# A change to a kernel

A Trainium2 kernel in Tile. Each change is traced through the code before it is run; then its result is given, and at the end why.

## The inputs

From the reference program:

~~~python
kernel_name = 'mk_xattn_ffn_d1_seqx_r2_e051e2'
~~~

The reference program's inputs, by name, type and shape:

~~~text
x: float32 [8, 224, 1024]
ctx_2048: float32 [8, 750, 1024]
itok_BxS_0_1023: int32 [8, 224]
L0_xattn_W_kvc: float32 [1024, 256]
L0_xattn_W_dq: float32 [1024, 384]
L0_xattn_W_uq: float32 [384, 2048]
L0_xattn_W_qr: float32 [384, 1024]
L0_xattn_W_uk: float32 [256, 2048]
L0_xattn_W_kr: float32 [256, 64]
L0_xattn_W_uv: float32 [256, 2048]
L0_xattn_W_o: float32 [2048, 1024]
L0_ffn_weight: float32 [1024, 1024]
L0_ffn_bias: float32 [1024]
~~~

## The kernel

This version passes the check below. Parts that the changes do not touch are left out, as marked.

~~~python
from contextlib import ExitStack
import numpy as np
import concourse.bass as bass
import concourse.tile as tile
from concourse import mybir
from concourse.masks import make_identity
from concourse._compat import with_exitstack
FP = mybir.dt.float32
FR = mybir.dt.float32r
I32 = mybir.dt.int32
U32 = mybir.dt.uint32
AF = mybir.ActivationFunctionType
ALU = mybir.AluOpType
AX = mybir.AxisListType
PSUM = bass.MemoryType.PSUM
B, LQ, LK, D = 8, 224, 750, 1024
H, HD, KVC, QC, R = 16, 128, 256, 384, 64
NTOK = B * LQ
# ... lines 19 to 25 stand in the diff
HQ = GQ // 2
NS = 128
GB = LQ // GQ
SG = 8
NST = NTOK // (GQ * SG)
TROWS = LK + 2 * 8 + 1
MEANROW = LK + 2 * LOOK
SMAX = LK - 1 + LOOK
BLK = 2 * LQ
# ... lines 35 to 44 stand in the diff
NB = NTOK // BLK
NEG = -1e30
LATER = mybir.DependencyInfo(mybir.DependencyClass.NoSync, mybir.DependencyReason.DATA)
EPS = 1e-5
SCALE = float(np.float32(1.0) / np.sqrt(HD + R).astype(np.float32))
@with_exitstack
def tile_window_mla_binary_ffn(
# ... lines 52 to 57 stand in the diff
    w_kvc: bass.AP,
    w_kr: bass.AP,
    w_dq: bass.AP,
    w_uq: bass.AP,
    w_qr: bass.AP,
    w_ukT: bass.AP,
    w_uv: bass.AP,
    w_o: bass.AP,
    w_f: bass.AP,
# ... lines 67 to 73 stand in the diff
):
    nc = tc.nc
    def cast(ap):
        return ap.bitcast(FP)
    def split(hi, lo, src, eng=nc.vector, after=None):
        a = nc.scalar.activation(hi, src, AF.Copy)
        with tc.issue_after(after) if after else ExitStack():
            b = eng.tensor_tensor(lo, src, cast(hi), ALU.subtract)
        return a.ins, b.ins
    def mm3(ps, ah, al, bh, bl, start, stop):
        nc.tensor.matmul(out=ps, lhsT=ah, rhs=bh, start=start, stop=False)
        nc.tensor.matmul(out=ps, lhsT=ah, rhs=bl, start=False, stop=False)
        nc.tensor.matmul(out=ps, lhsT=al, rhs=bh, start=False, stop=stop)
# ... lines 87 to 94 stand in the diff
    qn_d = [dram.tile([H, 128, 2, n * SG * GQ], FP, name=f"qn{s}") for s, n in blocks]
    qr_d = [dram.tile([H * 32, 2, BLK], FP, name=f"qr{n}") for n in range(NB)]
# ... lines 97 to 109 stand in the diff
    epst = const.tile([128, 1], FP, name="epst")
    nc.vector.memset(epst, EPS)
    rest = ctx.enter_context(ExitStack())
    wap = pool(rest, "wa", side="right")
    stgp = pool(rest, "stg", bufs=5, side="right")
    def weights():
        return wap.tile([128, 2, 4096], FR, name="wa", tag="wa")
    def stage():
        return stgp.tile([128, 1024], FR, name="stg", tag="stg")
    def load_weights(dst, src, n, lo=nc.vector):
        for c in range(0, n, 1024):
            raw = cast(stage())
            nc.sync.dma_start(out=raw, in_=src[:, bass.ds(c, 1024)])
            split(dst[0][:, bass.ds(c, 1024)], dst[1][:, bass.ds(c, 1024)], raw, lo)
            yield
    def pieces(t0, m):
        for i, (s, n) in enumerate(blocks):
            lo, hi = max(t0, s * SG * GQ), min(t0 + m, (s + n) * SG * GQ)
            if lo < hi:
                yield i, lo, hi
    def load_qn(i, h):
        n = blocks[i][1] * SG * GQ
# ... lines 132 to 152 stand in the diff
    with ExitStack() as p01:
        xq = pool(p01, "xq")
        uqp = pool(p01, "uqp")
        tpp = pool(p01, "tpp", bufs=2, space=PSUM)
        dqt = weights()
        dq = [dqt[:, i, 0 : NCK * QC] for i in range(2)]
        uq = [uqp.tile([128, 3 * H * HD], FR, name=f"uq{i}") for i in range(2)]
# ... lines 160 to 175 stand in the diff
            ks = pool(p0, "ks", bufs=2)
            kps = pool(p0, "kps", bufs=3, space=PSUM)
            fps = pool(p0, "fps", bufs=3, space=PSUM)
            wk = [kc.tile([128, NCK, KVC + R], FR, name=f"wk{i}") for i in range(2)]
            warm = fps.tile([128, 128], FP, name="warm", tag="f")
            for _ in range(8):
                nc.tensor.matmul(out=warm, lhsT=ones, rhs=ones, start=True, stop=True)
            wkr = kc.tile([128, 2, 96], FP, name="wkr")
            nc.sync.dma_start(out=wkr[:, :, 0:R], in_=w_kr)
            nc.sync.dma_start(out=wkr[:, :, R:], in_=w_kr[:, :, 0 : 96 - R])
            wraw = [cast(stage()) for _ in range(2)]
            for k in range(0, NCK, 2):
                nc.sync.dma_start(out=wraw[k // 4][:, bass.ds(k % 4 * KVC, 2 * KVC)], in_=w_kvc[:, bass.ds(k * KVC, 2 * KVC)])
# ... lines 189 to 195 stand in the diff
                for c in range(4):
                    nc.tensor.transpose(tp[:, c, :], part[:, bass.ts(c, 128)], ident)
                nc.vector.tensor_copy(wTs[i], tp)
            for k, part, wT in zip(range(0, NCK, 2), parts, wTs):
                k2 = slice(k, k + 2)
                split(wk[0][:, k2, 0:KVC], wk[1][:, k2, 0:KVC], part.rearrange("p (k c) -> p k c", c=KVC), nc.gpsimd)
                fold = fps.tile([128, 2, 96], FP, name="fold", tag="f")
                for j in range(2):
                    for c in range(2):
                        nc.tensor.matmul(
                            out=fold[:, j, :], lhsT=wT[:, 2 * j + c, :], rhs=wkr[:, c, :], start=c == 0, stop=c == 1
                        )
                split(wk[0][:, k2, KVC:], wk[1][:, k2, KVC:], fold[:, :, 0:R])
# ... lines 209 to 219 stand in the diff
                yield from load_weights(uq, w_uq, 3 * H * HD)
                segs = kc.tile([NS, NTOK // GQ], I32, name="segs")
                nc.sync.dma_start(out=segs, in_=seg_slot)
                segf = kc.tile([NS, NTOK // GQ], FP, name="segf")
                nc.vector.tensor_scalar(segf, segs, 0.0, float(SMAX), ALU.max, ALU.min)
                nc.vector.tensor_scalar(idx, segf, cslot[:, 0:1], cslot[:, 1:2], ALU.mult, ALU.add)
                yield
                nc.vector.tensor_scalar(segf, segf, cslot[:, 1:2], None, ALU.add)
                low = kc.tile([NS, NTOK // GQ], FP, name="low")
                nc.vector.tensor_scalar(low, segf, float(LOOK), NEG / SCALE, ALU.is_lt, ALU.mult)
                nc.vector.tensor_scalar(segf, segf, float(SMAX), NEG / SCALE, ALU.is_gt, ALU.mult)
                nc.vector.tensor_tensor(negs, low, segf, ALU.add)
                yield
                dd = cslot[:, 3 : 3 + GQ].unsqueeze(1).to_broadcast([NS, LQ // GQ, GQ])
                for b in range(B):
                    sa = kc.tile([NS, LQ], I32, name="sa", bufs=2)
                    nc.sync.dma_start(out=sa, in_=seg_all[:, bass.ts(b, LQ)].to_broadcast([NS, LQ]))
                    tm, m = kc.tile([NS, LQ], FP, name="tm"), kc.tile([NS, LQ], FP, name="m", bufs=2)
                    nc.vector.tensor_scalar(tm, sa, 0.0, None, ALU.is_lt)
                    nc.vector.tensor_scalar(m, sa, float(SMAX), None, ALU.is_gt)
                    nc.vector.tensor_tensor(tm, tm, m, ALU.add)
                    m3 = m.rearrange("p (g q) -> p g q", q=GQ)
                    nc.vector.tensor_scalar(m3, dd, -1.0, cslot[:, 2:3], ALU.mult, ALU.add)
                    nc.vector.tensor_tensor(m, m, tm, ALU.mult)
                    nc.vector.tensor_tensor(m3, m3, dd, ALU.add)
                    nc.sync.dma_start(out=mexp_d[:, bass.ts(b, LQ)], in_=m)
                    yield
            def mean_row(b, kvs):
# ... lines 248 to 263 stand in the diff
                for t in range(NKT):
                    raw = cast(stage())[:, : NCK * KT]
# ... lines 266 to 287 stand in the diff
                nc.gpsimd.tensor_tensor(t1, kr, ropek[:, 0], ALU.mult)
                nc.gpsimd.tensor_tensor(t2[:, :, 0:32], kr[:, :, 32:64], ropek[:, 1, :, 0:32], ALU.mult)
# ... lines 290 to 297 stand in the diff
                pass
            for _ in first:
                pass
        with ExitStack() as p1:
            qw = pool(p1, "qw")
            qs = pool(p1, "qs", bufs=2)
            qps = pool(p1, "qps", bufs=6, space=PSUM)
            qrw = [qw.tile([128, 3 * H * R], FR, name=f"qrw{i}") for i in range(2)]
            ropeq = qw.tile([128, 2, LQ], FP, name="ropeq")
            nc.sync.dma_start(out=ropeq, in_=c_ropeq)
            qr_job = load_weights(qrw, w_qr, 3 * H * R)
            def project(w, width, m, qc):
                ps = qps.tile([128, BLK], FP, name="ps")
                for k in range(3):
                    c = bass.ds(k * width + m * 128, 128)
                    mm3(ps, w[0][:, c], w[1][:, c], qc[0][:, k, :], qc[1][:, k, :], k == 0, k == 2)
                return ps
            def project_rope(n, h4, qc):
                pa = project(qrw, H * R, 2 * h4, qc)
                pb = project(qrw, H * R, 2 * h4 + 1, qc)
                cs, sn = (ropeq[:, i, :].unsqueeze(1).to_broadcast([128, 2, LQ]) for i in range(2))
                ts = [qs.tile([128, 2, LQ], FP, name=f"t{i}", bufs=1) for i in range(4)]
                for t, (p, r) in zip(ts, ((pa, cs), (pb, sn), (pa, sn), (pb, cs))):
                    nc.vector.tensor_tensor(t, p.rearrange("p (b t) -> p b t", b=2), r, ALU.mult)
                st = qs.tile([128, 2, 2, LQ], FP, name="qst")
                nc.gpsimd.tensor_tensor(st[:, 0], ts[0], ts[1], ALU.subtract)
                nc.gpsimd.tensor_tensor(st[:, 1], ts[2], ts[3], ALU.add)
                nc.sync.dma_start(out=qr_d[n][bass.ts(h4, 128)], in_=st.rearrange("p a b t -> p a (b t)"))
            def compress(n, xnT):
                qc = [qw.tile([128, 3, BLK], FR, name=f"qc{i}", bufs=2) for i in range(2)]
                for m in range(3):
                    ps = qps.tile([128, BLK], FP, name="ps")
                    for k in range(NCK):
                        c = bass.ds(k * QC + m * 128, 128)
                        mm3(ps, dq[0][:, c], dq[1][:, c], xnT[0][:, k, :], xnT[1][:, k, :], k == 0, k == NCK - 1)
                    split(qc[0][:, m, :], qc[1][:, m, :], ps)
                    if n == 0:
                        next(mean, None)
                        next(qr_job, None)
                return qc
            qc = compress(0, xnT)
            for n in range(NB):
                if n + 1 < NB:
# ... lines 341 to 347 stand in the diff
                        if n + 2 == NB:
                            ukt = weights()
                            uk = [ukt[:, i, :] for i in range(2)]
                            uk_job = load_weights(uk, w_ukT, H * KVC)
                            kept = []
                            for i in (1, 0):
                                t = xp.tile([128, NCK, BLK], FR, name=f"xnT{i}", tag=f"xnT{i}")
                                t = t.rearrange("p k (i t) -> p k i t", i=2)
                                kept += [t[:, k] for k in range(NCK)]
                    if n == NB - 1 and m < 4:
                        next(uk_job)
                    ps = project(uq, H * HD, m, qc)
                    st = stage()[:, 0 : 2 * BLK].rearrange("p (i t) -> p i t", i=2)
                    w = BLK if n + 1 < NB else LQ
                    split(st[:, 0, :w], st[:, 1, :w], ps[:, :w])
                    if w < BLK:
                        split(kept[m][:, 0, :], kept[m][:, 1, :], ps[:, w:])
                    for i, lo, hi in pieces(n * BLK, w):
                        o = blocks[i][0] * SG * GQ
                        nc.sync.dma_start(
                            out=qn_d[i][m][:, :, lo - o : hi - o], in_=cast(st[:, :, lo - n * BLK : hi - n * BLK])
# ... lines 369 to 374 left out
    pv = ExitStack()
    asm = pool(pv, "asm", bufs=2)
    vpe = pool(pv, "vpe", bufs=2)
    vwin = pool(pv, "vwin", bufs=VWIN)
    pvp = ExitStack()
# ... lines 380 to 405 stand in the diff
            qas[i] = qap.tile([128, 2, H, QB], FP, name="qa")
            for h in range(H):
                qn = kept[h] if i == turns[0] else load_qn(i, h)
                for c in range(2):
                    ps = aps.tile([128, 512], FP, name="b", tag="b")[:, :nt]
                    cols = bass.ds(h * KVC + c * 128, 128)
# ... lines 412 to 428 stand in the diff
            nc.vector.tensor_tensor(
                comp, comp, negs[:, bass.ts(st, SG)].unsqueeze(2).to_broadcast([NS, SG, H]), ALU.add
            )
            cp = apt.tile([128, 128], FP, name="cp", tag="sm")
            nc.tensor.transpose(cp, comp.rearrange("p a h -> p (a h)"), ident)
            yield
            full = [128, 2, HQ, WIN]
            mx = asm.tile(full[:3], FP, name="mx", bufs=1)
            nc.vector.tensor_reduce(mx, slots(cp), AX.X, ALU.max)
            tsc = asm.tile(full, FP, name="tsc", bufs=1)
            nc.vector.tensor_tensor(tsc, slots(cp), mx.unsqueeze(3).to_broadcast(full), ALU.subtract)
            ex = asm.tile(full, FP, name="ex", bufs=1)
            nc.scalar.activation(ex, tsc, AF.Exp, scale=SCALE)
            yield
            sm = asm.tile(full[:3], FP, name="sm", bufs=1)
            nc.vector.tensor_reduce(sm, ex, AX.X, ALU.add)
            nc.vector.reciprocal(sm, sm)
            nc.vector.tensor_tensor(slots(pr), ex, sm.unsqueeze(3).to_broadcast(full), ALU.mult)
            yield
            pp = apt.tile([128, 128], FP, name="pp", tag="sm")
            nc.tensor.transpose(pp, pr, ident)
            pts = asm.tile([NS, 128], FP, name="pts", bufs=1)
            nc.scalar.activation(pts, pp, AF.Copy)
# ... lines 452 to 467 stand in the diff
        wts, qas, gathers = {}, {}, {}
        pending = iter(())
        turns = [len(blocks) - 1] + list(range(len(blocks) - 1))
        groups = [gg for i in turns for gg in range(blocks[i][0] * SG, sum(blocks[i]) * SG)]
        place = {gg: p for p, gg in enumerate(groups)}
        for h, _ in enumerate(absorb(turns[0])):
            if h == H // 2:
                load_qr(groups[0] // GB)
        for i, follow in zip(turns, turns[1:] + [None]):
            s0, ns = blocks[i]
            tok0 = s0 * SG * GQ
            qa = qas.pop(i)
            nxt = iter(()) if follow is None else absorb(follow)
            if follow is None:
                uvt = weights()
                uv = [uvt[:, e, :] for e in range(2)]
                uv_job = load_weights(uv, w_uv, 2 * H * HD)
            done = 1
            next(nxt, None)
            for st in range(s0, s0 + ns):
                comp = asm.tile([NS, SG, H], FP, name="comp")
# ... lines 489 to 497 stand in the diff
                        next(uv_job, None)
                    sp = asp.tile([NS, RUN, H, HQ], FP, name="sp")
                    for e in range(RUN):
# ... lines 501 to 509 stand in the diff
                        done += 1
                pending = softmax(st, comp)
            for _ in nxt:
                pass
    p2r.close()
    pair = ExitStack()
    final = blocks[-1][0] * SG
    outer = ctx.enter_context(ExitStack())
    vps = pool(pvp, "vps", bufs=7, space=PSUM)
    pet = xp.tile([NS, SHARES, H, GQ], FP, name="xnT1", tag="xnT1")
    pts, mxs = {}, {}
    def prepare(gg, after):
        st, g = gg // SG, gg % SG
        if st not in pts:
            pts[st] = vpe.tile([NS, SG, H], FP, name="pt", bufs=2)
# ... lines 525 to 536 stand in the diff
            if after is not None:
                then.enter_context(tc.issue_after(after))
            nc.vector.tensor_tensor(
                pe, pts[st][:, g, :].unsqueeze(2).to_broadcast([NS, H, GQ]),
                mxs[st][:, g, :].unsqueeze(1).to_broadcast([NS, H, GQ]), ALU.mult,
            )
        return win, pe
    def values(gg):
        win, pe = pes.pop(gg)
# ... lines 546 to 552 stand in the diff
    def get_ready(limit, after):
        nonlocal ready
        while ready < min(limit, NTOK // GQ):
            pes[ready] = prepare(ready, after)
            ready += 1
# ... lines 558 to 563 left out
    for i, (s0, ns) in enumerate(blocks):
        tok0, nt = s0 * SG * GQ, ns * SG * GQ
        g0, g1 = s0 * SG, (s0 + ns) * SG
        if i in (0, len(blocks) - 1):
            pair.close()
            ocp = pool(pair, "oc", side="right")
            if i:
                pel = ocp.tile([NS, NTOK // GQ - final - 4, H, GQ], FP, name="pel")
# ... lines 572 to 574 left out
        for gg in range(g0, g1):
            ahead(min(gg + 3, g1))
            if gg in (1, 3, 5, 7):
                next(pending, None)
            op = ops.pop(gg)
            toks = bass.ds(gg * GQ - tok0, GQ)
            _, done = split(oc[0][:, :, :, toks], oc[1][:, :, :, toks], op)
            n = g1 - g0
            get_ready(g0 + min(n + 3, EARLY + 1 + (gg - g0 + 1) * (n + 5 - EARLY) // n), done)
        get_ready(g1 + (4 if g1 == final else EARLY), done)
        ahead(g1 + 3)
        if i + 1 == len(blocks):
            pv.close()
            px.close()
            wrp = pool(outer, "wrp", bufs=2)
            wpa = pool(outer, "wpa")
            oxl = pool(outer, "oxl")
# ... lines 592 to 600 stand in the diff
                i = order[n]
                if i not in ots:
                    ots[i] = values_slot(slots[n])
                heads = slice(k, k + m)
                raw = oxl.tile([128, 4, 128], FP, name="ov", bufs=4)[:, :m]
                for j, lo, hi in pieces(i * 128, 128):
                    o = blocks[j][0] * SG * GQ
                    nc.sync.dma_start(
                        out=raw[:, :, lo - i * 128 : hi - i * 128], in_=ot_d[j][:, heads, lo - o : hi - o]
                    )
                split(ots[i][:, 0, heads], ots[i][:, 1, heads], raw)
# ... lines 612 to 614 left out
        for h in range(H):
            ps = vps.tile([128, 512], FP, name="v", tag="v")[:, :nt]
            for c in range(2):
                cols = bass.ds(c * H * HD + h * HD, HD)
                mm3(ps, uv[0][:, cols], uv[1][:, cols], oc[0][:, c, h, :nt], oc[1][:, c, h, :nt], c == 0, c == 1)
            so = cast(stage())[:, 0:nt]
            nc.scalar.activation(so, ps, AF.Copy)
            nc.sync.dma_start(out=ot_d[i][:, h], in_=so)
            if i + 1 == len(blocks):
                if h % 2 == 1 and len(wo) < WOA:
                    load_wo(wpa, len(wo), done)
# ... lines 626 to 634 left out
    ftp = pool(ctx, "ftp", bufs=2, space=PSUM)
    cps = pool(ctx, "cps", bufs=3, space=PSUM)
    al = wrp.tile([128, D], FP, name="al", bufs=1)
    asum = wrp.tile([128, NCK], FP, name="asum", bufs=1)
    def load_x(i):
        xts[i] = oxr.tile([128, D], FP, name="xt", bufs=2)
# ... lines 641 to 651 left out
    def residual(i):
        add = nc.vector.tensor_tensor(xts[i], pss[i].rearrange("p a b -> p (a b)"), xts[i], ALU.add)
# ... lines 654 to 663 left out
    x1s, xns, xTs = {}, {}, {}
    def fetch(i):
        x1s[i] = (wrp.tile([128, D], FP, name="x1", tag="raw") if i < 2 else fx.tile([128, D], FP, name="x1", bufs=5))
        nc.sync.dma_start(out=x1s[i], in_=x1_d[i])
    def turn(i):
        xn = xns.pop(i)
        if i == 0:
            xT = [early[:, 0, 8 * e : 8 * e + 8] for e in range(2)]
        else:
            xT = [fx.tile([128, NCK, 128], FR, name=f"xT{e}") for e in range(2)]
        for half in range(2):
            tp = ftp.tile([128, 4, 128], FP, name="tp")
            for k in range(4):
                nc.tensor.transpose(tp[:, k, :], xn[half][:, bass.ts(k, 128)], ident)
            rows = slice(half * 4, half * 4 + 4)
            split(xT[0][:, rows], xT[1][:, rows], tp)
        xTs[i] = xT
    for n, i in enumerate(order):
# ... lines 682 to 688 left out
        if n in (4, 5):
            for k in range(4 * n - 16, 4 * n - 12):
                raw = wrp.tile([128, D], FP, name="raw", tag="raw")
                nc.sync.dma_start(out=raw, in_=w_f[k])
                nc.vector.tensor_reduce(asum[:, k : k + 1], raw, AX.X, ALU.add, apply_absolute_value=True)
        if n == 6:
            diag = wrp.tile([128, NCK, 128], FP, name="diag", tag="raw")
            for k in range(NCK):
                nc.vector.tensor_scalar(diag[:, k], ident, asum[:, k : k + 1], None, ALU.mult)
            for hf in range(2):
                tp = ftp.tile([128, 4, 128], FP, name="tp")
                nc.tensor.matmul(out=tp, lhsT=ones, rhs=diag[:, 4 * hf : 4 * hf + 4, :], start=True, stop=True)
                nc.scalar.activation(al[:, bass.ts(hf, 512)], tp.rearrange("p a b -> p (a b)"), AF.Copy, scale=2.0 / D)
        if n == 9:
            for e in range(2):
# ... lines 704 to 710 stand in the diff
            contract(i, k)
    adds = [residual(i) for i in last]
    pc.close()
    with ExitStack() as pf:
        fx = pool(pf, "fx", bufs=2, side="right")
        fw = pool(pf, "fw", side="right")
        sg = [fw.tile([128, D], FR, name=f"sg{k}") for k in range(NCK)]
        for k in range(NCK):
            wr = fw.tile([128, D], FP, name="wr", bufs=4)
            load = nc.sync.dma_start(out=wr, in_=w_fT[k])
            sign = nc.vector.tensor_scalar(sg[k], wr, 0.0, 0.5, ALU.is_ge, ALU.subtract)
            for add in adds:
                tc.add_manual_dep(add.ins, sign.ins.name, LATER, reason="signs first")
        bs = fw.tile([128, D], FP, name="bs")
        nc.sync.dma_start(out=bs, in_=bias.to_broadcast([128, D]))
# ... lines 726 to 736 stand in the diff
            x1 = x1s.pop(i)
            nc.gpsimd.tensor_tensor(x1, x1, bs, ALU.add)
            end = i == NTT - 1
            cuts = [(0, 512), (512, 256), (768, 256)] if end else [(0, 512), (512, 512)]
            y = fx.tile([128, D], FP, name="y", bufs=3)
            for j, (c, n) in enumerate(cuts):
                if j != 1:
                    yp = cps.tile([128, 2, 512], FP, name="ps")
                ps, c = yp[:, j % 2, :n], bass.ds(c, n)
                for k in range(NCK):
                    for e in range(2):
                        nc.tensor.matmul(
                            out=ps, lhsT=xT[e][:, k], rhs=sg[k][:, c],
                            start=k == 0 and e == 0, stop=k == NCK - 1 and e == 1,
                        )
                nc.vector.tensor_tensor(y[:, c], ps, al[:, c], ALU.mult)
                eng = nc.vector if end else nc.gpsimd
                eng.tensor_tensor(y[:, c], y[:, c], x1[:, c], ALU.add)
                nc.sync.dma_start(out=out[bass.ts(i, 128), c], in_=y[:, c])
def _rope_angles(pos):
    half = R // 2
# ... lines 758 to 778 stand in the diff
        w = np.asarray(w)
        return w.reshape(w.shape[0] // 128, 128, w.shape[1]).transpose(1, 0, 2)
    seg = np.asarray(itok_BxS_0_1023).reshape(NTOK // GQ, GQ)
    slot = np.zeros((NS, NTOK // GQ), seg.dtype)
    for a in range(2):
        slot[a * 64 : a * 64 + HQ * WIN] = np.repeat(seg[:, a * HQ : (a + 1) * HQ], WIN, axis=1).T
    ctx = np.asarray(ctx_2048).reshape(B * NKT, KT, NCK, 128).transpose(0, 3, 2, 1)
    uk = np.asarray(L0_xattn_W_uk).reshape(KVC, H, HD).transpose(2, 1, 0)
# ... lines 787 to 792 stand in the diff
        "w_kvc": chunks(L0_xattn_W_kvc).reshape(128, -1),
        "w_kr": chunks(L0_xattn_W_kr),
        "w_dq": chunks(L0_xattn_W_dq).reshape(128, -1),
        "w_uq": chunks(L0_xattn_W_uq).reshape(128, -1),
        "w_qr": chunks(qr).reshape(128, -1),
        "w_ukT": uk.reshape(128, -1),
        "w_uv": chunks(L0_xattn_W_uv).reshape(128, -1),
        "w_o": chunks(L0_xattn_W_o),
        "w_f": np.asarray(L0_ffn_weight).reshape(NCK, 128, D),
        "w_fT": np.asarray(L0_ffn_weight).T.reshape(NCK, 128, D),
        "bias": np.asarray(L0_ffn_bias).reshape(1, D),
    }
    a.update(_constants())
    return {f"in_{k}": np.ascontiguousarray(v) for k, v in a.items()}
def _build(arrays):
    import concourse.bacc as _bacc
    nc = _bacc.Bacc("TRN2", target_bir_lowering=False, num_devices=1)
    args = [
        nc.dram_tensor(k, v.shape, mybir.dt.from_np(v.dtype), kind="ExternalInput").ap() for k, v in arrays.items()
    ]
    args.append(nc.dram_tensor("out_0", (NTOK, D), FP, kind="ExternalOutput").ap())
# ... lines 814 to 816 left out
def kernel(**inputs):
# ... lines 818 to 820 left out
    return r.results[0]["out_0"].reshape(B, LQ, D)
~~~

## The check

Each version is built for the chip and then run in the instruction-level simulator with its race detector on. The run must end, and the outputs must be finite and agree with the reference within bounds. A version can fail by a data race, a semaphore race, a deadlock, NaN or inf, wrong values, a read of memory that it has not written, or a refusal by the build. The simulator fills memory that was never written with NaN and refuses most reads of bytes that still belong to an earlier tile. Tile gives a tile its slot at its first write; tiles of one tag take their slots in the order in which the code first writes them, while other ready work may be reordered; a deadlock over slots is found when the kernel is built. The race detector takes semaphore waits and drains, with what follows from them, as order. Queue order serves between TensorE's matmuls and transposes, except in the row-tile case below; on another engine it does not order a compute instruction's write after an earlier compute instruction's read, whatever the distance. It also counts as data races, when nothing orders them, two engines on one PSUM bank and 32-partition quadrant, reads included; two matmuls from different row tiles of one tiling mode into one bank and quadrant; and two Pool instructions in which different Q7 cores both read or both write the same 16 partitions, the cores being counted from each operand's start partition. A wait on an engine's compute instruction covers its earlier compute instructions. Most reads of SBUF or PSUM bytes last written under another tensor's name are refused, padding included.

## Change 1, to the kernel above

~~~diff
--- before.py
+++ after.py
@@ -19,7 +19,6 @@
 KT, NKT = 125, 6
 NCK = D // 128
 KW = KVC + R
-WW = 3 * 128
 LOOK = 8
 WIN = LOOK + 1
 GQ = 14
@@ -35,10 +34,10 @@
 TQ = 112
 QB = 3 * SG * GQ
 NTT = NTOK // 128
-AWIN = 8
+AWIN = 5
 RUN = 4
-AHEAD = 3
-VWIN = 16
+AHEAD = 4
+VWIN = 11
 SHARES = 16
 EARLY = 13
 WOA = 2
@@ -52,6 +51,7 @@
     ctx: ExitStack,
     tc: tile.TileContext,
     x: bass.AP,
+    xT: bass.AP,
     ctxT: bass.AP,
     seg_slot: bass.AP,
     seg_all: bass.AP,
@@ -67,7 +67,6 @@
     w_fT: bass.AP,
     bias: bass.AP,
     c_slot: bass.AP,
-    c_mask: bass.AP,
     c_ropek: bass.AP,
     c_ropeq: bass.AP,
     out: bass.AP,
@@ -87,8 +86,8 @@
     def pool(stack, name, bufs=1, **kw):
         return stack.enter_context(tc.tile_pool(name=name, bufs=bufs, reuse_waits="tile", **kw))
     dram = ctx.enter_context(tc.tile_pool(name="dram", bufs=1, space=bass.MemoryType.DRAM))
-    kvt = [dram.tile([TROWS, KW], FP, name=f"kvt{b}") for b in range(B)]
-    kct = [dram.tile([TROWS, KVC], FP, name=f"kct{b}") for b in range(B)]
+    tables = [[dram.tile([TROWS, KW], FP, name=f"keys{i}_{b}") for i in range(2)] for b in range(B)]
+    spans = [(slice(0, KVC), slice(KVC, KW)), (slice(R, KW), slice(0, R))]
     blocks = []
     for n in (2, 3, 3, 3, 3, 2):
         blocks.append((sum(m for _, m in blocks), n))
@@ -97,13 +96,14 @@
     pt_d = [dram.tile([NS, SG * H], FP, name=f"pt{s}") for s in range(NST)]
     mexp_d = dram.tile([NS, NTOK], FP, name="mexp_d")
     ot_d = [dram.tile([128, H, n * SG * GQ], FP, name=f"ot{s}") for s, n in blocks]
+    st_d = [dram.tile([1, 2, BLK], FP, name=f"st{n}") for n in range(NB)]
     x1_d = [dram.tile([128, D], FP, name=f"x1_{i}") for i in range(NTT)]
     const = pool(ctx, "const")
     ident = const.tile([128, 128], FP, name="ident")
     make_identity(nc, ident)
     ones = const.tile([128, 128], FP, name="ones")
     nc.vector.memset(ones, 1.0)
-    cslot = const.tile([NS, 3 + GQ], FP, name="cslot")
+    cslot = const.tile([NS, 3 + GQ + HQ], FP, name="cslot")
     nc.gpsimd.dma_start(out=cslot, in_=c_slot)
     idx = const.tile([NS, NTOK // GQ], U32, name="idx")
     negs = const.tile([NS, NTOK // GQ], FP, name="negs")
@@ -132,21 +132,26 @@
         qn = stage()[:, 0 : 2 * n].rearrange("p (i t) -> p i t", i=2)
         nc.sync.dma_start(out=cast(qn), in_=qn_d[i][h])
         return qn
-    def layernorm(p, xt, rows, xn=None):
+    def moments(p, xt, rows, mean, rstd):
         stats = p.tile([128, 2, 6], FP, name="stats")
-        for s in range(2):
-            nc.vector.bn_stats(stats[:rows, s, :], xt[:, bass.ts(s, 512)])
+        for e in range(2):
+            nc.vector.bn_stats(stats[:rows, e, :], xt[:, bass.ts(e, 512)])
         mv = p.tile([128, 2], FP, name="mv")
         nc.vector.bn_aggr(mv[:rows], stats[:rows].rearrange("p a b -> p (a b)"))
+        if mean is not None:
+            nc.vector.tensor_copy(mean, mv[:rows, 0:1])
+        nc.scalar.activation(rstd, mv[:rows, 1:2], AF.Sqrt, bias=epst[:rows])
+        nc.vector.reciprocal(rstd, rstd)
+        return mv
+    def layernorm(p, xt, xn=None):
         rstd = p.tile([128, 1], FP, name="rstd")
-        nc.scalar.activation(rstd[:rows], mv[:rows, 1:2], AF.Sqrt, bias=epst[:rows])
-        nc.vector.reciprocal(rstd[:rows], rstd[:rows])
+        mv = moments(p, xt, 128, None, rstd)
         if xn is None:
-            whole = p.tile([rows, D], FP, name="xn")
-            nc.vector.tensor_scalar(whole, xt, mv[:rows, 0:1], rstd[:rows], ALU.subtract, ALU.mult)
+            whole = p.tile([128, D], FP, name="xn")
+            nc.vector.tensor_scalar(whole, xt, mv[:, 0:1], rstd, ALU.subtract, ALU.mult)
             return [whole[:, bass.ts(e, 512)] for e in range(2)]
         for e in range(2):
-            nc.vector.tensor_scalar(xn[e], xt[:, bass.ts(e, 512)], mv[:rows, 0:1], rstd[:rows], ALU.subtract, ALU.mult)
+            nc.vector.tensor_scalar(xn[e], xt[:, bass.ts(e, 512)], mv[:, 0:1], rstd, ALU.subtract, ALU.mult)
         return xn
     px = ctx.enter_context(ExitStack())
     xp = pool(px, "xp")
@@ -160,16 +165,26 @@
         def norm_block(n):
             xnT = [xp.tile([128, NCK, BLK], FR, name=f"xnT{i}", tag=f"xnT{i}") for i in range(2)]
             yield xnT
+            both = xq.tile([TQ, 2, BLK // TQ], FP, name="both")
             for s in range(BLK // TQ):
                 xt = cast(stage())[:TQ]
-                (nc.gpsimd if n else nc.sync).dma_start(out=xt, in_=x[bass.ds(n * BLK + s * TQ, TQ), :])
-                xn = layernorm(xq, xt, TQ)
-                for half in range(2):
-                    tp = tpp.tile([128, 4, TQ], FP, name="tp", tag="tp")
-                    for k in range(4):
-                        nc.tensor.transpose(tp[:, k, :], xn[half][:, bass.ts(k, 128)], ident[:TQ, :TQ])
-                    cols, rows = bass.ts(s, TQ), slice(half * 4, half * 4 + 4)
-                    split(xnT[0][:, rows, cols], xnT[1][:, rows, cols], tp)
+                nc.sync.dma_start(out=xt, in_=x[bass.ds(n * BLK + s * TQ, TQ), :])
+                moments(xq, xt, TQ, both[:, 0, s : s + 1], both[:, 1, s : s + 1])
+                yield
+            nc.sync.dma_start(out=st_d[n][0].rearrange("i (s p) -> p i s", p=TQ), in_=both)
+            mb = xq.tile([128, 2, BLK], FP, name="mb")
+            nc.sync.dma_start(
+                out=mb.rearrange("p i t -> p (i t)"),
+                in_=st_d[n].rearrange("o i t -> o (i t)").to_broadcast([128, 2 * BLK]),
+            )
+            mean, rstd = (mb[:, i, :].unsqueeze(1).to_broadcast([128, 2, BLK]) for i in range(2))
+            for k in range(0, NCK, 2):
+                t = cast(stage())[:, : 2 * BLK]
+                nc.sync.dma_start(out=t, in_=xT[n][:, bass.ds(k * BLK, 2 * BLK)])
+                t = t.rearrange("p (k t) -> p k t", k=2)
+                nc.gpsimd.tensor_tensor(t, t, mean, ALU.subtract)
+                nc.vector.tensor_tensor(t, t, rstd, ALU.mult)
+                split(xnT[0][:, k : k + 2], xnT[1][:, k : k + 2], t)
                 yield
         with ExitStack() as p0:
             kc = pool(p0, "kc")
@@ -189,7 +204,7 @@
             ropek = kc.tile([KT, 2, NKT, R], FP, name="ropek")
             parts = [wraw[k // 4][:, bass.ds(k % 4 * KVC, 2 * KVC)] for k in range(0, NCK, 2)]
             wTs = [kc.tile([128, 4, 128], FP, name=f"wT{i}") for i in range(2)]
-            wT = xq.tile([128, 8, 128], FP, name="xn")
+            wT = xq.tile([128, 8, 128], FP, name="mb")
             wTs += [wT[:, 0:4], wT[:, 4:8]]
             for i, part in enumerate(parts):
                 tp = (tpp if i < 2 else fps).tile([128, 4, 128], FP, name="tp", tag="tp" if i < 2 else "f")
@@ -209,11 +224,10 @@
             zero = kc.tile([LOOK, KW], FP, name="zero")
             nc.vector.memset(zero, 0.0)
             def pads(b):
-                for t in (kvt[b], kct[b]):
-                    w = t.shape[1]
-                    nc.sync.dma_start(out=t[0:LOOK, :], in_=zero[:, :w])
-                    nc.sync.dma_start(out=t[LOOK + LK : MEANROW, :], in_=zero[:, :w])
-                nc.sync.dma_start(out=kvt[b][MEANROW : MEANROW + 1, KVC:], in_=zero[0:1, KVC:])
+                for t, (_, rope) in zip(tables[b], spans):
+                    nc.sync.dma_start(out=t[0:LOOK, :], in_=zero)
+                    nc.sync.dma_start(out=t[LOOK + LK : MEANROW, :], in_=zero)
+                    nc.sync.dma_start(out=t[MEANROW : MEANROW + 1, rope], in_=zero[0:1, 0:R])
             def jobs():
                 nc.sync.dma_start(out=ropek, in_=c_ropek)
                 yield from load_weights(dq, w_dq, NCK * QC)
@@ -248,16 +262,18 @@
                 ksum = xq.tile([KT, KVC], FP, name="ksum")
                 nc.vector.tensor_reduce(ksum, kvs[:, :, 0:KVC].rearrange("p t c -> p c t"), AX.X, ALU.add)
                 yield
-                mp = tpp.tile([128, KVC], FP, name="mp", tag="tp")
-                nc.tensor.matmul(out=mp, lhsT=ones[:KT, :], rhs=ksum, start=True, stop=True)
-                mrow = xq.tile([1, KVC], FP, name="mrow")
-                nc.scalar.activation(mrow, mp[0:1, :], AF.Copy, scale=1.0 / LK)
-                nc.gpsimd.dma_start(out=kvt[b][MEANROW : MEANROW + 1, 0:KVC], in_=mrow)
-                nc.gpsimd.dma_start(out=kct[b][MEANROW : MEANROW + 1, :], in_=mrow)
+                mp = tpp.tile([128, 2], FP, name="mp", tag="tp")
+                for c in range(2):
+                    nc.tensor.matmul(out=mp[:, c : c + 1], lhsT=ksum[:, bass.ts(c, 128)], rhs=ones[:KT, 0:1], start=True, stop=True)
+                mean = xq.tile([128, 2], FP, name="mean")
+                nc.scalar.activation(mean, mp, AF.Copy, scale=1.0 / LK)
+                for t, (kv, _) in zip(tables[b], spans):
+                    nc.gpsimd.dma_start(out=t[MEANROW : MEANROW + 1, kv].rearrange("o (c p) -> p (o c)", p=128), in_=mean)
                 yield
             job = jobs()
             mean = iter(())
             first = norm_block(0)
+            starts = [(b, t) for b in (B - 3, B - 2) for t in (1, 4)] + [(B - 1, t) for t in (0, 2, 3, 4)]
             xnT = next(first)
             for b in range(B):
                 kvs = ks.tile([KT, NKT, KW], FP, name="kvs")
@@ -266,22 +282,23 @@
                     load = nc.sync.dma_start(out=raw, in_=ctxT[b * NKT + t])
                     ch = ks.tile([128, NCK * KT], FR, name="ch")
                     cl = ks.tile([128, NCK * KT], FR, name="cl")
-                    parts = split(ch, cl, raw)
+                    halves = split(ch, cl, raw)
                     ps = kps.tile([KT, KVC + R], FP, name="kvp")
                     for k in range(NCK):
                         c = bass.ts(k, KT)
                         mm3(ps, ch[:, c], cl[:, c], wk[0][:, k, :], wk[1][:, k, :], k == 0, k == NCK - 1)
                     nc.scalar.activation(kvs[:, t, 0 : KVC + R], ps, AF.Copy)
                     with ExitStack() as after:
-                        for ins in (load.ins, *parts):
+                        for ins in (load.ins, *halves):
                             after.enter_context(tc.issue_after(ins))
-                        next(job, None)
+                        if t % 2:
+                            next(job, None)
                         if t == 3:
                             pads(b)
+                        if (b, t) in starts:
+                            next(first)
                     if t == 2:
                         next(mean, None)
-                    if (b, t) in ((B - 2, 1), (B - 2, 4), (B - 1, 1), (B - 1, 3)):
-                        next(first)
                 kr = kvs[:, :, KVC : KVC + R]
                 t1 = ks.tile([KT, NKT, R], FP, name="t1", bufs=1)
                 t2 = ks.tile([KT, NKT, R], FP, name="t2", bufs=1)
@@ -290,8 +307,9 @@
                 nc.gpsimd.tensor_tensor(t2[:, :, 32:64], kr[:, :, 0:32], ropek[:, 1, :, 32:64], ALU.mult)
                 nc.gpsimd.tensor_tensor(kr, t1, t2, ALU.add)
                 keys = slice(LOOK, LOOK + LK)
-                nc.gpsimd.dma_start(out=kvt[b][keys, :].rearrange("(t p) c -> p t c", p=KT), in_=kvs)
-                nc.gpsimd.dma_start(out=kct[b][keys, :].rearrange("(t p) c -> p t c", p=KT), in_=kvs[:, :, 0:KVC])
+                nc.gpsimd.dma_start(out=tables[b][0][keys, :].rearrange("(t p) c -> p t c", p=KT), in_=kvs)
+                for to, at in zip(spans[1], spans[0]):
+                    nc.gpsimd.dma_start(out=tables[b][1][keys, to].rearrange("(t p) c -> p t c", p=KT), in_=kvs[:, :, at])
                 mean = mean_row(b, kvs)
                 next(mean)
             for _ in job:
@@ -341,7 +359,7 @@
                     nxt = norm_block(n + 1)
                     xnT = next(nxt)
                 for m in range(H):
-                    if n + 1 < NB and m % 2 == 0:
+                    if n + 1 < NB:
                         next(nxt, None)
                     if n + 1 < NB and m == 13:
                         qn = compress(n + 1, xnT)
@@ -380,26 +398,20 @@
     apt = pool(pvp, "apt", bufs=1, space=PSUM)
     with ExitStack() as p2:
         awin = pool(p2, "awin")
-        awt = pool(p2, "awt", bufs=5)
+        awt = pool(p2, "awt", bufs=3)
         aps = pool(p2, "aps", bufs=5, space=PSUM)
         asp = pool(p2, "asp", bufs=2, space=PSUM)
-        maskt = awin.tile([64 + GQ, LQ], FP, name="maskt")
-        nc.gpsimd.dma_start(out=maskt[64:], in_=c_mask)
-        wins = [awin.tile([NS, WW], FP, name=f"win{i}") for i in range(AWIN)]
-        for win in wins:
-            nc.gpsimd.memset(win[:, KW + GQ :], 0.0)
-            nc.gpsimd.tensor_copy(win[:, KW : KW + GQ], cslot[:, 3 : 3 + GQ])
+        query = cslot[:, 3 + GQ :].unsqueeze(1).to_broadcast([NS, RUN * H, HQ])
         qrt, qrs = [], {}
         def load_qr(b):
             i = len(qrs) % 2
             if len(qrt) == i:
                 qr = xp.tile([128, NCK, BLK], FR, name=f"xnT{1 - i}", tag=f"xnT{1 - i}")
                 qrt.append(qr.rearrange("p k (e t) -> p (k e) t", e=2))
-                nc.vector.tensor_copy(qrt[i][64 : 64 + GQ], maskt[64:].unsqueeze(1).to_broadcast([GQ, H, LQ]))
             n, off = b * LQ // BLK, b * LQ % BLK
             src = qr_d[n].rearrange("(h r) a t -> r h a t", r=32)
-            for a in range(2):
-                nc.sync.dma_start(out=cast(qrt[i][bass.ds(a * 32, 32)]), in_=src[:, :, a, bass.ds(off, LQ)])
+            for a in range(4):
+                nc.sync.dma_start(out=cast(qrt[i][bass.ds(a * 32, 32)]), in_=src[:, :, a % 2, bass.ds(off, LQ)])
             qrs[b] = cast(qrt[i])
         def absorb(i):
             nt = blocks[i][1] * SG * GQ
@@ -412,17 +424,21 @@
                     mm3(ps, uk[0][:, cols], uk[1][:, cols], qn[:, 0, :], qn[:, 1, :], True, True)
                     nc.scalar.activation(qas[i][:, c, h, :nt], ps, AF.Copy)
                 yield
-        def window(gg):
-            win = wins[place[gg] % AWIN]
-            gathers[place[gg]] = nc.gpsimd.indirect_dma_start(
-                win[:, :KW], None, kvt[gg // GB], bass.IndirectOffsetOnAxis(ap=idx[:, gg : gg + 1], axis=0)
-            )
-            tp = aps.tile([128, 512], FP, name="b", tag="b")[:, :WW]
-            for c in range(3):
-                nc.tensor.transpose(tp[:, bass.ts(c, 128)], win[:, bass.ts(c, 128)], ident)
-            wt = awt.tile([128, 3, NS], FP, name="wt")
-            nc.vector.tensor_copy(wt.rearrange("p c s -> p (c s)"), tp)
-            return wt
+        def windows(gg):
+            win = awin.tile([NS, 2 * KW], FP, name="win", bufs=AWIN)
+            for i in range(2):
+                gathers[place[gg] + i] = nc.gpsimd.indirect_dma_start(
+                    win[:, bass.ts(i, KW)], None, tables[gg // GB][i],
+                    bass.IndirectOffsetOnAxis(ap=idx[:, gg + i : gg + i + 1], axis=0),
+                )
+            wt = awt.tile([128, 5, NS], FP, name="wt")
+            for c, n in ((0, 3), (3, 2)):
+                tp = aps.tile([128, 512], FP, name="b", tag="b")[:, : n * NS]
+                for k in range(n):
+                    nc.tensor.transpose(tp[:, bass.ts(k, NS)], win[:, bass.ts(c + k, 128)], ident)
+                nc.vector.tensor_copy(wt[:, c : c + n].rearrange("p c s -> p (c s)"), tp)
+            for i in range(2):
+                wts[gg + i] = wt, i
         def slots(t):
             return t.rearrange("p (a s) -> p a s", a=2)[:, :, : HQ * WIN].rearrange("p a (q j) -> p a q j", j=WIN)
         def softmax(st, comp):
@@ -452,16 +468,16 @@
             nc.sync.dma_start(out=pt_d[st], in_=pts)
             yield
         def score(sp, gg, qa, tok0):
-            wt = wts.pop(gg)
+            wt, i = wts.pop(gg)
+            rope = bass.ts(i, R)
             for c in range(3):
-                k = 128 if c < 2 else 64 + GQ
                 for a in range(2):
+                    half = bass.ts(a, 64)
                     if c < 2:
-                        q = qa[:, c, :, bass.ds(gg * GQ - tok0 + a * HQ, HQ)]
+                        w, q = wt[:, 3 * i + c, half], qa[:, c, :, bass.ds(gg * GQ - tok0 + a * HQ, HQ)]
                     else:
-                        q = qrs[gg // GB][:k, :, bass.ds(gg % GB * GQ + a * HQ, HQ)]
-                    half = bass.ts(a, 64)
-                    nc.tensor.matmul(out=sp[half], lhsT=wt[:k, c, half], rhs=q, start=c == 0, stop=c == 2)
+                        w, q = wt[rope, 2, half], qrs[gg // GB][rope, :, bass.ds(gg % GB * GQ + a * HQ, HQ)]
+                    nc.tensor.matmul(out=sp[half], lhsT=w, rhs=q, start=c == 0, stop=c == 2)
         pr = asm.tile([128, NS], FP, name="pr", bufs=1)
         nc.gpsimd.memset(pr[:, 63:64], 0.0)
         nc.gpsimd.memset(pr[:, NS - 1 : NS], 1.0)
@@ -489,9 +505,9 @@
                 for g in range(0, SG, RUN):
                     gg = st * SG + g
                     b, p = gg // GB, place[gg]
-                    for n in groups[p : p + RUN + AHEAD]:
+                    for n in groups[p : p + RUN + AHEAD : 2]:
                         if n not in wts:
-                            wts[n] = window(n)
+                            windows(n)
                     if gg % GB == 0 and p + GB < len(groups):
                         load_qr(groups[p + GB] // GB)
                     if follow is None:
@@ -501,9 +517,10 @@
                         score(sp[:, e], gg + e, qa, tok0)
                     for _ in range(2):
                         next(pending, None)
+                    own = asm.tile([NS, RUN * H, HQ], FP, name="own", bufs=1)
+                    nc.vector.tensor_tensor(own, sp.rearrange("p e h q -> p (e h) q"), query, ALU.mult)
                     nc.vector.tensor_reduce(
-                        comp[:, g : g + RUN, :].rearrange("p a h -> p (a h)"),
-                        sp.rearrange("p e h q -> p (e h) q"), AX.X, ALU.max,
+                        comp[:, g : g + RUN, :].rearrange("p a h -> p (a h)"), own, AX.X, ALU.add
                     )
                     while done * ns * SG < H * (gg + RUN - s0 * SG):
                         next(nxt, None)
@@ -525,12 +542,12 @@
             nc.sync.dma_start(out=pts[st].rearrange("p g h -> p (g h)"), in_=pt_d[st])
             mxs[st] = vpe.tile([NS, SG, GQ], FP, name="mx", bufs=2)
             nc.sync.dma_start(out=mxs[st].rearrange("p g q -> p (g q)"), in_=mexp_d[:, bass.ts(st, SG * GQ)])
-        win = vwin.tile([NS, KVC], FP, name="win")
+        win = vwin.tile([NS, KW], FP, name="win")
         with ExitStack() as then:
             if gg < VWIN:
                 then.enter_context(tc.issue_after(gathers[NTOK // GQ - 1 - 24 - 2 * (VWIN - gg)].ins))
             nc.gpsimd.indirect_dma_start(
-                win, None, kct[gg // GB], bass.IndirectOffsetOnAxis(ap=idx[:, gg : gg + 1], axis=0)
+                win, None, tables[gg // GB][1], bass.IndirectOffsetOnAxis(ap=idx[:, gg : gg + 1], axis=0)
             )
         pe = pet[:, gg % SHARES] if gg < final + 4 else pel[:, gg - final - 4]
         with ExitStack() as then:
@@ -546,7 +563,7 @@
         op = vps.tile([128, 512], FP, name="v", tag="v")[:, : 2 * H * GQ]
         op = op.rearrange("p (c h q) -> p c h q", c=2, h=H)
         for c in range(2):
-            nc.tensor.matmul(out=op[:, c], lhsT=win[:, bass.ts(c, 128)], rhs=pe, start=True, stop=True)
+            nc.tensor.matmul(out=op[:, c], lhsT=win[:, bass.ds(R + c * 128, 128)], rhs=pe, start=True, stop=True)
         return op
     ready, made = 0, 0
     pes, ops = {}, {}
@@ -592,9 +609,15 @@
             wo, ots, xts, pss = {}, {}, {}, {}
             def load_wo(p, k, after=None):
                 wo[k] = [p.tile([128, D], FR, name=f"wo{k}_{e}") for e in range(2)]
-                raw = wrp.tile([128, D], FP, name="raw", tag="raw")
-                nc.sync.dma_start(out=raw, in_=w_o[:, k, :])
-                split(wo[k][0], wo[k][1], raw, after=after)
+                if k < WOA or k % 2 == 0:
+                    raw = wrp.tile([128, D], FP, name="raw", tag="raw")
+                    nc.sync.dma_start(out=raw, in_=w_o[:, k, :])
+                    split(wo[k][0], wo[k][1], raw, after=after)
+                    return
+                for c in (slice(0, 512), slice(512, 1024)):
+                    raw = oxl.tile([128, 4, 128], FP, name="ov", bufs=4).rearrange("p h t -> p (h t)")
+                    nc.sync.dma_start(out=raw, in_=w_o[:, k, c])
+                    split(wo[k][0][:, c], wo[k][1][:, c], raw, after=after)
             def values_slot(s):
                 return (oxr if s == 2 else oxl).tile([128, 2, H, 128], FR, name=f"ot{s}", tag=f"ot{s}")
             def load_part(n, k, m):
@@ -704,7 +727,7 @@
                 fetch(e)
     early = values_slot(0)
     for i in range(2):
-        xns[i] = layernorm(wrp, x1s[i], 128, [oxl.tile([128, 512], FP, name="ov", bufs=4) for _ in range(2)])
+        xns[i] = layernorm(wrp, x1s[i], [oxl.tile([128, 512], FP, name="ov", bufs=4) for _ in range(2)])
     turn(0)
     for k in range(H):
         for i in last:
@@ -726,11 +749,11 @@
         with tc.issue_after(sign.ins), tc.issue_after(load.ins):
             turn(1)
             fetch(2)
-            xns[2] = layernorm(fx, x1s[2], 128)
+            xns[2] = layernorm(fx, x1s[2])
         for i in range(NTT):
             if 0 < i < NTT - 2:
                 fetch(i + 2)
-                xns[i + 2] = layernorm(fx, x1s[i + 2], 128)
+                xns[i + 2] = layernorm(fx, x1s[i + 2])
             if 0 < i < NTT - 1:
                 turn(i + 1)
             xT = xTs.pop(i)
@@ -758,21 +781,21 @@
     inv = np.float32(1.0) / np.float32(10000.0) ** (np.arange(half, dtype=np.float32) / np.float32(half))
     return (pos.astype(np.float32)[..., None] * inv.astype(np.float32)).astype(np.float64)
 def _constants():
-    c_slot = np.zeros((NS, 3 + GQ), np.float32)
+    c_slot = np.zeros((NS, 3 + GQ + HQ), np.float32)
     c_slot[:, 1] = MEANROW
     for q in range(GQ):
         p = np.arange(WIN) + q // HQ * 64 + q % HQ * WIN
         c_slot[p, 0] = 1.0
         c_slot[p, 1] = np.arange(WIN)
         c_slot[p, 3 + q] = 1.0
+        c_slot[p, 3 + GQ + q % HQ] = 1.0
     c_slot[NS - 1, 2] = 1.0
-    c_mask = np.where(np.arange(LQ) % GQ == np.arange(GQ)[:, None], 0.0, -(2.0**100)).astype(np.float32)
     ang = _rope_angles(np.arange(LK).reshape(NKT, KT).T)
     c, s = np.cos(ang), np.sin(ang)
     c_ropek = np.stack([np.concatenate([c, c], -1), np.concatenate([-s, s], -1)], 1).astype(np.float32)
     ang = np.tile(_rope_angles(np.arange(LQ)).T, (4, 1))
     c_ropeq = np.stack([np.cos(ang), np.sin(ang)], 1).astype(np.float32)
-    return {"c_slot": c_slot, "c_mask": c_mask, "c_ropek": c_ropek, "c_ropeq": c_ropeq}
+    return {"c_slot": c_slot, "c_ropek": c_ropek, "c_ropeq": c_ropeq}
 def _arrays(x, ctx_2048, itok_BxS_0_1023, L0_xattn_W_kvc, L0_xattn_W_dq, L0_xattn_W_uq, L0_xattn_W_qr,
             L0_xattn_W_uk, L0_xattn_W_kr, L0_xattn_W_uv, L0_xattn_W_o, L0_ffn_weight, L0_ffn_bias):
     def chunks(w):
@@ -787,6 +810,7 @@
     qr = np.asarray(L0_xattn_W_qr).reshape(QC, 4, 4, 2, 32).transpose(0, 1, 3, 2, 4).reshape(QC, H * R)
     a = {
         "x": np.asarray(x).reshape(NTOK, D),
+        "xT": np.asarray(x).reshape(NB, BLK, NCK, 128).transpose(0, 3, 2, 1).reshape(NB, 128, NCK * BLK),
         "ctxT": ctx.reshape(B * NKT, 128, NCK * KT),
         "seg_slot": slot,
         "seg_all": seg.reshape(1, NTOK),
~~~

### Trace

1. Hunks in order.
- Constants: `WW` removed; AWIN 5, AHEAD 4, VWIN 11.
- New input `xT`; `c_mask` removed.
- `kvt`/`kct` become `tables[b][0..1]`, each [767, 320]; table 1 holds rope in 0:64 and kv in 64:320.
- New DRAM `st_d` [1, 2, 448]; `cslot` gains 7 columns.
- `layernorm` split into `moments`.
- `norm_block`: stats go to `both`, then `st_d`, then `mb`; GpSimd subtract, Vector multiply, `split`; 8 yields.
- `wT` renamed "mb"; `pads` and `mean_row` rewritten; job pacing `t % 2`; `starts`.
- Key DMAs into both tables; `next(nxt)` on every m.
- `awt` bufs 3; mask removed; `load_qr` fills 128 partitions; `windows` gathers pairs.
- `score`: rope matmul on partitions `bass.ts(i, R)`, into PSUM tag `sp`.
- `own` select and add-reduce; value window 320 wide; `load_wo` uses tag "ov"; host constants.

2. Table coverage. Rows 0:8 and 758:766 get `zero` at full width. Rows 8:758 get `kvs`, and for table 1 `to` = 64:320 takes `at` = 0:256 and `to` = 0:64 takes 256:320. Row 766 gets zero in `rope` and `mean` in `kv`. All 767×320 elements are written in both tables, once each.

3. `mean_row`. `mp[:, c:c+1]` has lhsT [125,128] and rhs [125,1]. Both matmuls are single with start=True in one bank; the second clears bits, not data, so column 0 survives. One Scalar copy reads both columns. The store `"o (c p) -> p (o c)"` has a DRAM last step of 128 elements, 256 one-element descriptors. The Trainium skill ("DMA: Bandwidth & Descriptors") describes this as one descriptor per element. Whether the builder accepts such a pattern is not visible in the printed code. The `st_d` store has the same form: 112×2×4 = 896 elements.

4. `norm_block`. BLK//TQ = 448/112 = 4, so there are 4 stat yields and 4 chunk yields. `starts` has 2+2+4 = 8 entries. The first `next(first)` before the loop takes `yield xnT`; 8 more calls take yields 1 to 8, so no StopIteration. `st_d[i, s*112+p] = both[p, i, s]` is token order, matching the `xT` layout (n, p, k·448+t). `t` is 896 ≤ 1024 columns. The GpSimd operands `t` and `mean` both start at partition 0 in SBUF, so each core keeps its own partitions. In p1 the generator ends by m = 8, before `compress` at m = 13.

5. Tag "mb", bufs 1. Is `wT` released before `mb` needs the slot? `wT` is written and read only in the weight-fold prologue; `mb` is first written at the fifth start, (7,0). `wT` is 4096 B and `mb` 3584 B, each fully written under its own tile before it is read. No cycle forms.

6. Jobs. dq has 3072/1024 = 3 yields, uq 6, masks 2+8, total 19. `t % 2` gives 3×8 = 24 calls, which is enough.

7. Window slots. `groups` starts 112..127, then 0..111; p is a multiple of 4, so steps of 2 hit even groups. GB = 16, so a pair shares one b. At p = 0, four `wt` tiles are requested (112, 114, 116, 118) against 3 slots. Is this a deadlock? The fourth `tensor_copy` waits for `wt` 112's release by `score`. The scores need `wt` 112/114, `qa`, `qrs` and an `sp` slot. `qa` is produced earlier, through tag "b". The fourth window holds 2 of the 5 "b" banks and other ready work may be reordered, so TensorE can run the scores. The comp reduce on Vector likewise does not depend on the stalled copy. No cycle appears in the printed lines. `gathers` index: 127−24−2·(11−gg) runs from 81 to 101; every place is set, two per call.

8. Layout of `wt`. The `win` columns are 0:256 kv0, 256:320 rope0, 320:384 rope1 and 384:640 kv1. Chunk 2 transposed has rope0 on partitions 0:64 and rope1 on 64:128. `3*i + c` gives chunks 0,1 or 3,4. `qrt` partitions 0:32, 32:64, 64:96, 96:128 take a%2 = 0,1,0,1, so either rope half sees the full query. All five chunks are written, and the indices are right.

9. Matmul tiling in `score`. For c < 2: K = 128, M = 64. For c = 2: K = 64, M = 64, with operands starting at partition 0 for i = 0 and at partition 64 for i = 1. The Trainium skill ("TensorE: Matmul & The Clock Gate") states that the row of the tile position follows the operands' start partition. The two cases are therefore different row tiles of the 64×64 mode. Before the change, k = 78 always started at partition 0.

10. The bank. `sp` is [128, 4, 16, 7] fp32 = 1792 B, one bank, and `score(sp[:, e], gg + e, ...)` runs e = 0..3 into it. First trip, gg = 112:
- e=0, i=0: row 0, partitions 0:64 then 64:128, bytes 0:448.
- e=1, i=1: row 64, the same partitions, bytes 448:896.
- e=2 is row 0 again and e=3 is row 64.
The e=0 and e=1 rope matmuls for a=0 both write quadrants 0 and 1 of one bank from different row tiles.

11. What orders them? Between them stand four full-row matmuls of e=1 on the same queue. These read `wt` and `qa`, which e=0 has already waited for: `wts[112]` and `wts[113]` are the same `wt`, and `qrs` is the same tile. No new wait on another engine arises, and none that follows from TensorE's e=0 completion. `next(pending)` and the `own` read come after the e loop. Both writers are TensorE instructions on one tile, so only queue order stands between them, and the check does not accept queue order across row tiles. The Trainium skill ("PSUM — Partial Sum Buffer") says different row tiles may not access one bank at once and software must synchronise them. The diff adds no separate PSUM tile, wait or drain. This is a data race on the first score run and on every later one.

12. Values, had the run continued. `query` is 1 at column q%7 of the slot's own query. `own` times it, summed, picks that score from finite values. Dead slots 63 and 127 have a zero row and idx = MEANROW, giving 0 plus `negs`. The start at c == 0 clears each half's bits before its group, with groups in sequence. The values hold.

13. Remaining places. The value `win` uses R + c·128 = 64:192 and 192:320 of table 1, which is kv; VWIN space is 11×1280 = 14080 B against 16384 B before. The score windows take 5×2560 = 12800 B against 12288 B plus the mask; `awt` takes 7680 B both ways. `load_wo` "ov" pieces are 2048 B, the tag's size, fully loaded before `split`. Their interleaving with `load_part` lies in lines left out.

14. Weighing. A build refusal of the element-wise DRAM stores, or a slot deadlock on `awt` or "ov", would come earlier, but the printed lines establish neither. The row-tile pair in one `sp` bank arises on every schedule. The forecast is a data race at the rope matmuls of groups 112 and 113.

Verdict before the run: it fails with a data race (chance of passing: 17 in 100).

### Result

The version failed with a data race.

~~~text
PsumBankConflict: PSUM bank conflict (core 0): PE WRITE(sp_4567) and the earlier PE WRITE(sp_4567) both use PSUM bank 6, partitions 0-31, and nothing orders them: the earlier instruction is PE instruction #2487 and engine PE is only synchronized with PE instructions through #2470. PSUM collision: two Tensor Engine matmuls from different row tiles (stationary operands at SBUF partitions 0 and 64, tiling mode 64x64) write the same PSUM bank quadrant (partitions 0-63 and 0-63) without ordering. The PE array runs different row tiles of one tiling mode concurrently; on trn2 this is NRT error 1004 (PSUM_COLLISION) at 4 or more fp32 columns per matmul and silently wrong sums at 1-2 columns.
Prior Instruction I-4572 :  PE Matmult wait:S[DMAHW0_49]>=640 out=[dt.float32@sp_4567_set:[[448, 64], [1, 112]]] in=[dt.float32@xnT1_4405_set:[[3584, 64], [224, 16], [1, 7]], dt.float32@wt_4501_set+256:[[640, 64], [1, 64]]] start_tensor_calc=False stop_tensor_calc=True tile_size=(64, 64) tile_position=(0, 0) 
Current Instruction I-4578 :  PE Matmult wait:S[DMAHW2_49]>=640 out=[dt.float32@sp_4567_set+112:[[448, 64], [1, 112]]] in=[dt.float32@xnT1_4405_set+229390:[[3584, 64], [224, 16], [1, 7]], dt.float32@wt_4501_set+41216:[[640, 64], [1, 64]]] start_tensor_calc=False stop_tensor_calc=True tile_size=(64, 64) tile_position=(64, 0) 
~~~

## Trying a fix

Steps 9 to 11 found it: I-4572 is the rope matmul of group 112 at tile_position (0, 0), I-4578 that of group 113 at (64, 0), both in bank 6 through sp_4567, with PE synchronized only through #2470, before #2487. Each row tile needs its own bank.

~~~diff
--- before.py
+++ after.py
@@ -402,5 +402,5 @@
         aps = pool(p2, "aps", bufs=5, space=PSUM)
         asp = pool(p2, "asp", bufs=2, space=PSUM)
-        query = cslot[:, 3 + GQ :].unsqueeze(1).to_broadcast([NS, RUN * H, HQ])
+        query = cslot[:, 3 + GQ :].unsqueeze(1).to_broadcast([NS, RUN // 2 * H, HQ])
         qrt, qrs = [], {}
         def load_qr(b):
@@ -513,14 +513,16 @@
                     if follow is None:
                         next(uv_job, None)
-                    sp = asp.tile([NS, RUN, H, HQ], FP, name="sp")
+                    sp = [asp.tile([NS, RUN // 2, H, HQ], FP, name="sp", tag="sp") for _ in range(2)]
                     for e in range(RUN):
-                        score(sp[:, e], gg + e, qa, tok0)
+                        score(sp[e % 2][:, e // 2], gg + e, qa, tok0)
                     for _ in range(2):
                         next(pending, None)
-                    own = asm.tile([NS, RUN * H, HQ], FP, name="own", bufs=1)
-                    nc.vector.tensor_tensor(own, sp.rearrange("p e h q -> p (e h) q"), query, ALU.mult)
-                    nc.vector.tensor_reduce(
-                        comp[:, g : g + RUN, :].rearrange("p a h -> p (a h)"), own, AX.X, ALU.add
-                    )
+                    for i2 in range(2):
+                        own = asm.tile([NS, RUN // 2 * H, HQ], FP, name="own", bufs=2)
+                        nc.vector.tensor_tensor(own, sp[i2].rearrange("p e h q -> p (e h) q"), query, ALU.mult)
+                        nc.vector.tensor_reduce(
+                            comp[:, g : g + RUN, :].rearrange("p (n i) h -> p n i h", i=2)[:, :, i2],
+                            own.rearrange("p (n h) q -> p n h q", h=H), AX.X, ALU.add,
+                        )
                     while done * ns * SG < H * (gg + RUN - s0 * SG):
                         next(nxt, None)
~~~

Even groups now use one live bank and odd groups another; reuse waits for the Vector read, which follows the matmuls. PSUM stays at 5 + 2 + 1 banks, and two `own` buffers take the former 1792 bytes. Both `sp` slots now serve one run, so the next run must wait for its reads, which depend on no later window. The main risk is a fault in the later phases, which the failed run never reached. Chance of passing: 77 in 100.

The patched version passed the check.

The pass confirms that pairs of this kind were the only fault the check met; the patched version was not run on a chip. It cures the fault: each `sp` tile takes rope matmuls of one row tile. The cause's "Each row tile needs its own bank" is too strict: a real wait between the pair would also do. Given up is an overlap: both `sp` slots serve one run, so the next run's scores wait for its Vector reads. The printed code shows no other place to mend.

## Why change 1 failed

The rule that the check states: queue order does not separate different row tiles of one tiling mode in one bank and quadrant, even at disjoint columns. The earlier kernel was protected because `wt[:k, c, half]` always started at partition 0. A run on a chip could fail too: the message names error 1004 from 4 fp32 columns per matmul, and these write 112. Whether the four full-row matmuls between the pair keep them apart on a chip is not shown.

The trace in hindsight. Steps 9 to 11 decided it.

Step 11 is false on "No new wait on another engine arises": I-4578 waits on `DMAHW2_49`, likely a `load_qr` load into partitions 64:128; that wait does not follow from TensorE's e=0 matmuls, so the race stands. Its "which e=0 has already waited for" is false for `wt` as well: the full-row matmuls of e=1 read chunks 3 and 4, which the second `tensor_copy` in `windows` writes and no matmul of e=0 reads. That copy follows only its own transposes, so it does not order the pair either.

The build went through, which settles the doubts of steps 3, 7 and 13 over strided DRAM stores and a slot deadlock on `awt` or "ov"; the patched version keeps those lines and passed.

To carry over. When a change makes matmul operands with K ≤ 64 start at different SBUF partitions, list the row tile and PSUM bank of each such matmul. Different row tiles of one tiling mode that write one bank and quadrant, even at disjoint columns, are not separated by queue order: give them separate PSUM banks or quadrants, or one start partition for their operands, or put a real wait or an explicit drain between them.
